# A change to a kernel

A Trainium2 kernel in raw Bass. Each change is traced through the code before it is run; then its result is given, and at the end why.

## The inputs

From the reference program:

~~~python
kernel_name = 'mk_rec_standalone_d1_rec_r8_3c8f42'
~~~

The reference program's inputs, by name, type and shape:

~~~text
r_dense: float32 [2048, 13]
r_sparse_idx: int32 [2048, 26]
L0_rec_emb: float32 [26, 12500, 64]
L0_rec_Wb0: float32 [13, 512]
L0_rec_bb0: float32 [512]
L0_rec_Wb1: float32 [512, 256]
L0_rec_bb1: float32 [256]
L0_rec_Wb2: float32 [256, 64]
L0_rec_bb2: float32 [64]
L0_rec_Wt0: float32 [415, 512]
L0_rec_bt0: float32 [512]
L0_rec_Wt1: float32 [512, 256]
L0_rec_bt1: float32 [256]
L0_rec_Wt2: float32 [256, 1]
L0_rec_bt2: float32 [1]
~~~

## The kernel

This version passes the check below. Parts that the changes do not touch are left out, as marked.

~~~python
from contextlib import ExitStack
import concourse.bass as bass
from concourse import mybir
import numpy as np
ALU = mybir.AluOpType
ACT = mybir.ActivationFunctionType
F32 = mybir.dt.float32
I32 = mybir.dt.int32
U8 = mybir.dt.uint8
P = 128
BATCH = 2048
TABLES = 26
VOCAB = 12500
DIM = 64
DENSE = 13
B0, B1 = 512, 256
T0, T1 = 512, 256
STEP = 2 * P
STEPS = BATCH // STEP
CHUNK = 4 * P
CHUNKS = BATCH // CHUNK
FIRST_CHUNKS = CHUNKS // 2
VECS = TABLES + 1
DSLOT = TABLES
SLOTS = 32
DELTAS = (VECS - 1) // 2
WRAP = VECS + DELTAS
PAIR_TILES = 3
PAIR_ROWS = DELTAS * VECS // PAIR_TILES
D_ROWS = DIM + 1
BOTTOM_LOADS = 7
RUNS = [(t, min(4, TABLES - t)) for t in range(0, TABLES, 4)]
NR = len(RUNS)
FETCHED = TABLES - 1
GATHERED = [min(n, FETCHED - t) for t, n in RUNS]
HEAD = 4
HEAD_COLS = 2 * RUNS[HEAD][0]
STEP_COLS = 2 * FETCHED
ROW_BYTES = 4 * DIM
PARTS = 4
PART = P // PARTS
PACE = 11
# ... lines 43 to 56 stand in the diff
        for i in range(VECS):
            j = (i + delta) % VECS
            hi, lo = max(i, j), min(i, j)
            tile, row = divmod((delta - 1) * VECS + i, PAIR_ROWS)
            order[tile, row] = DIM + hi * (hi - 1) // 2 + lo
    order[PAIR_TILES, 0:DIM] = np.arange(DIM)
    order[PAIR_TILES, DIM] = DIM + DELTAS * VECS
    return order
def build(nc, x, idx, fetch_idx, emb, wb0, bb0, wb1, bb1, wb2, bb2, wt0, wt1, bt1, wt2, bt2, out):
    emb_rows = emb.rearrange("t v d -> (t v) d")
    emb_bytes = emb.rearrange("t v d -> (t v d)").bitcast(U8)
    with ExitStack() as ctx:
        def sb(name, shape, dt=F32):
            return ctx.enter_context(nc.sbuf_tensor(name, shape, dt))
        def ps(name, shape):
            return ctx.enter_context(nc.psum_tensor(name, shape, F32))
        def sem(name):
            return ctx.enter_context(nc.semaphore(name))
        wb0_sb = sb("wb0_sb", [DENSE, B0])
        wb1_sb = sb("wb1_sb", [P, B0 // P, B1])
        wb2_sb = sb("wb2_sb", [P, B1 // P, DIM])
        wt0_sb = sb("wt0_sb", [P, PAIR_TILES + 1, T0])
        wt1_sb = sb("wt1_sb", [P, T0 // P, T1])
        bb0_sb = sb("bb0_sb", [P, B0 // P])
        bb1_sb = sb("bb1_sb", [P, B1 // P])
        bb2_sb = sb("bb2_sb", [DIM, 1])
        bt1_sb = sb("bt1_sb", [1, T1])
        wt2_sb = sb("wt2_sb", [P, T1])
        bt2_sb = sb("bt2_sb", [P, 1])
        ident = sb("ident", [P, P])
        ones = sb("ones", [P, P])
        idx_raw = sb("idx_raw", [P, IDX_COLS], I32)
# ... lines 89 to 94 stand in the diff
        late_fetch_base = sb("late_fetch_base", [2 * PARTS, PART], I32)
        fetched = sb("fetched", [P, STEPS, 2 * DIM])
        x_t = sb("x_t", [DENSE, BATCH])
        hb0 = sb("hb0", [P, B0 // P, CHUNK])
        hb1 = sb("hb1", [P, B1 // P, CHUNK])
        d_all = sb("d_all", [DIM, BATCH])
        d_t = sb("d_t", [D_ROWS, 2, P])
        rows = sb("rows", [P, TABLES, 2 * DIM])
        vecs_st = sb("vecs_st", [P, P, SLOTS])
        vecs_mv = sb("vecs_mv", [P, P, 2, VECS])
        gram_s = [sb(f"gram_s{u}", [P, WRAP * SLOTS]) for u in range(2)]
        feat = sb("feat", [P, 2, DELTAS * VECS])
        feat_t = sb("feat_t", [PAIR_ROWS, 2, PAIR_TILES, P])
        ht0_t = sb("ht0_t", [P, T0 // P, P])
        ht1_w = sb("ht1_w", [P, T1])
        logits = sb("logits", [P, 2 * STEPS])
        probs = sb("probs", [P, 2 * STEPS])
        ps_turn = [ps(f"ps_turn{b}", [P, 4, P]) for b in range(2)]
        ps_gram = ps("ps_gram", [P, 2, 512])
# ... lines 114 to 122 left out
        table_ready = sem("table_ready")
        ident_ready = sem("ident_ready")
        pads_ready = sem("pads_ready")
        idx_done = sem("idx_done")
# ... lines 127 to 135 stand in the diff
        fetch_landed = [[sem(f"fetch_landed{h}_{i}") for i in range(STEPS)] for h in range(2)]
        late_fetch_landed = sem("late_fetch_landed")
        late_fetch_base_ready = sem("late_fetch_base_ready")
        fetched_moved = sem("fetched_moved")
# ... lines 140 to 145 left out
        d_placed = sem("d_placed")
        d_copied = sem("d_copied")
        vecs_act = sem("vecs_act")
        vecs_dve = sem("vecs_dve")
# ... lines 150 to 168 left out
        ps_b0 = [ps_gram[:, 0, :], ps_gram[:, 1, :], ps_feat[0][:, :, :].rearrange("p a c -> p (a c)"),
                 ps_feat[1][:, :, :].rearrange("p a c -> p (a c)")]
        ps_b2 = ps_turn[0][0:DIM, :, :].rearrange("p a c -> p (a c)")
# ... lines 172 to 179 left out
        def turned_rows(r):
            first, n = RUNS[r]
            bank = ps_turn[r % 2]
            yield vecs_st[:, :, first:first + n].rearrange("p c t -> p t c"), bank[:, 0:n, :]
            for h in range(2):
                part = slice(DIM * h, DIM * (h + 1))
# ... lines 186 to 204 stand in the diff
                min_val=0, max_val=(TABLES * VOCAB - 1) * ROW_BYTES,
                skip_runtime_bounds_check_because="the indices were clamped to their table on the chip")
            return places
        def landing(i, h, p):
            return fetched[p:p + 1, i, h * DIM:(h + 1) * DIM].bitcast(U8)
        turned_tiles = [bank[0:PAIR_ROWS, 0, :] for bank in (ps_feat[1], ps_turn[0], ps_turn[1])]
        def unrolled_last(k):
            lo, hi = TILE_DELTAS[k:k + 2]
            return (feat[:, 1, lo * VECS:hi * VECS].rearrange("p (e i) -> p e i", e=hi - lo),
                    bass.AP(gram_s[1], SLOTS * (lo + 1), [[WRAP * SLOTS, P], [SLOTS, hi - lo], [SLOTS + 1, VECS]]))
        def keep_pace(engine, part):
            i, n = divmod(PACE * part, STEP_COLS)
            i, r = divmod(i * NR + min(n // 8, NR - 1) - 1, NR)
            if i >= 0:
                engine.wait_ge(rows_landed[r], (i + 1) * (32 * GATHERED[r]))
        def unrolled_pairs(u):
            return (feat[:, u, :].rearrange("p (e i) -> p e i", e=DELTAS),
                    bass.AP(gram_s[u], SLOTS, [[WRAP * SLOTS, P], [SLOTS, DELTAS], [SLOTS + 1, VECS]]))
        block = ctx.enter_context(nc.Block())
        @block.sync
        def _(sp):
            sp.dma_start(idx_raw[:, 0:STEP_COLS], idx[:, 0:STEP_COLS]).then_inc(idx_loaded, 16)
            sp.dma_start(fetch_raw[:, :], fetch_idx).then_inc(fetch_idx_loaded, 16)
            sp.dma_start(idx_raw[:, STEP_COLS:], idx[:, STEP_COLS:]).then_inc(idx_rest_loaded, 16)
            sp.dma_start(wb0_sb[:, :], wb0).then_inc(bottom_loaded, 16)
            sp.dma_start(wb1_sb[:, :, :], wb1.rearrange("(k p) n -> p k n", p=P)).then_inc(bottom_loaded, 16)
            sp.dma_start(wb2_sb[:, :, :], wb2.rearrange("(k p) n -> p k n", p=P)).then_inc(bottom_loaded, 16)
            sp.dma_start(wt0_sb[:, :, :], wt0.rearrange("k p n -> p k n")).then_inc(top_loaded, 16)
            sp.dma_start(wt1_sb[:, :, :], wt1.rearrange("(k p) n -> p k n", p=P)).then_inc(top_loaded, 16)
            sp.wait_ge(fetch_done, 5)
            for i in range(STEPS):
                for q in range(PARTS):
                    keep_pace(sp, i * PARTS + q)
                    places = load_places(mybir.EngineType.SP, 0, q, i)
                    for j in range(PART):
                        sp.dma_start(landing(i, 0, q * PART + j), emb_bytes[bass.ds(places[j], ROW_BYTES)])\
                            .then_inc(fetch_landed[0][i], 16)
            sp.wait_ge(rows_turned, STEPS * NR)
            for jj in range(4):
# ... lines 244 to 274 stand in the diff
                    for r in range(lo, hi):
# ... lines 276 to 297 stand in the diff
                for m in range(B0 // P):
                    nc.tensor.matmul(ps_b0[m], wb0_sb[:, m * P:(m + 1) * P], x_t[:, bass.ds(c * CHUNK, CHUNK)],
                                     start=True, stop=True).then_inc(b0_summed, 1)
            def bottom_12(c, last=False):
                pe.wait_ge(b0_relu, c + 1)
                for m in range(B1 // P):
                    for k in range(B0 // P):
                        summed = nc.tensor.matmul((ps_t0, ps_t1)[m][:, :], wb1_sb[:, k, m * P:(m + 1) * P],
                                                  hb0[:, k, :], start=(k == 0), stop=(k == B0 // P - 1))
                    summed.then_inc(b1_summed, 1)
                if not last:
                    bottom_0(c + 1)
                pe.wait_ge(b1_relu, c + 1)
                for k in range(B1 // P):
                    summed = nc.tensor.matmul(ps_b2, wb2_sb[:, k, :], hb1[:, k, :],
                                              start=(k == 0), stop=(k == B1 // P - 1))
                summed.then_inc(b2_summed, 1)
            def turn(i, r):
                first, n = RUNS[r]
                pe.wait_ge(rows_landed[r], (i + 1) * (32 * GATHERED[r]))
                if r == NR - 1:
                    pe.wait_ge(fetched_moved, i + 1)
                if r >= 2:
                    pe.wait_ge(vecs_dve, i * NR + (r - 1))
# ... lines 322 to 353 stand in the diff
                    pe.wait_ge(d_placed, i + 1)
                else:
                    pe.wait_ge(gram_turned, i * 4 + 2)
                for b in range(2):
                    for g in range(HALF // 2):
                        for v in range(4):
                            c = 64 * u + 16 * v + b * (HALF // 2) + g
                            summed = nc.tensor.matmul(
                                ps_gram[32 * v:32 * v + 32, b, g * 2 * VECS:(g + 1) * 2 * VECS],
                                vecs_st[:, c, :], vecs_mv[:, c, :, :].rearrange("p h t -> p (h t)"),
# ... lines 364 to 399 stand in the diff
                    nc.tensor.matmul(ps_feat[1][:, 2:4, :].rearrange("p a c -> p (a c)"), wt1_sb[:, 0, 0:P], wt1_sb[:, 0, :],
                                     start=True, stop=True)
            def turn_feat_last():
                pe.wait_ge(first_tile_packed, 1)
                nc.tensor.transpose(turned_tiles[0], feat[:, 1, 0:PAIR_ROWS], ident[:, :]).then_inc(first_tile_turned, 1)
                pe.wait_ge(feat_packed, STEPS * 2)
                nc.tensor.transpose(turned_tiles[1], feat[:, 1, PAIR_ROWS:2 * PAIR_ROWS], ident[:, :]).then_inc(feat_turned, 1)
                pe.wait_ge(last_tile_packed, 1)
                nc.tensor.transpose(turned_tiles[2], feat[:, 1, 2 * PAIR_ROWS:], ident[:, :]).then_inc(last_tile_turned, 1)
            def top_0_d_last(m):
                if m % 2 == 0:
                    pe.wait_ge((t0_low, t0_high)[m // 2], STEPS * 2 - 1)
                nc.tensor.matmul(top_0_blocks_last(m // 2)[:, m % 2, :], wt0_sb[0:D_ROWS, PAIR_TILES, m * P:(m + 1) * P],
                                 d_t[:, 1, :], start=(m % 2 == 0), stop=False)
            def top_0_last(k, m):
                last = k == PAIR_TILES - 1
                summed = nc.tensor.matmul(top_0_blocks_last(m // 2)[:, m % 2, :], wt0_sb[0:PAIR_ROWS, k, m * P:(m + 1) * P],
                                          feat_t[:, 1, k, :], start=False, stop=(last and m % 2 == 1))
                if last and m % 2 == 1:
                    summed.then_inc(t0_summed, 1)
            def turn_feat(i, u):
                pe.wait_ge(feat_packed, i * 2 + u + 1)
                for k in range(PAIR_TILES):
                    turned = nc.tensor.transpose(ps_feat[u][0:PAIR_ROWS, k, :],
                                                 feat[:, u, k * PAIR_ROWS:(k + 1) * PAIR_ROWS], ident[:, :])
                turned.then_inc(feat_turned, 1)
            def top_0(i, u, blocks=range(T0 // P)):
                for m in blocks:
                    if m == 0 and u == 0:
                        pe.wait_ge(d_copied, i + 1)
# ... lines 430 to 435 left out
                    for k in range(PAIR_TILES):
                        summed = nc.tensor.matmul(top_0_blocks(u, m // 2)[:, m % 2, :],
                                                  wt0_sb[0:PAIR_ROWS, k, m * P:(m + 1) * P],
                                                  feat_t[:, u, k, :], start=False, stop=(k == PAIR_TILES - 1))
                    if m % 2 == 1:
                        summed.then_inc(t0_summed, 1)
            def top_1_bias(i, u):
                if u == 1:
                    pe.wait_ge(logit_ready, i * 2 + 1)
                nc.tensor.matmul(ps_t1[:, 0:T1], ones[0:1, :], bt1_sb[:, :], start=True, stop=False)
            def top_1_sum(i, u):
                for k in range(T0 // P):
                    if k == 0:
                        pe.wait_ge(t0_low, i * 2 + u + 1)
                    if k == 2:
                        pe.wait_ge(t0_high, i * 2 + u + 1)
                    summed = nc.tensor.matmul(ps_t1[:, 0:T1], ht0_t[:, k, :], wt1_sb[:, k, :],
                                              start=False, stop=(k == T0 // P - 1))
                summed.then_inc(t1_summed, 1)
            def top_1(i, u):
                top_1_bias(i, u)
                top_1_sum(i, u)
# ... lines 458 to 470 left out
            def land(i, turn_run):
# ... lines 472 to 475 left out
                top_1(i - 1, 0)
# ... lines 477 to 479 left out
                top_1(i - 1, 1)
# ... lines 481 to 486 left out
                turn_feat(i, 0)
                turn_feat(i, 1)
            def last_step():
                i = STEPS - 1
# ... lines 491 to 525 stand in the diff
                for m in range(T0 // P):
                    top_0_last(0, m)
                pe.wait_ge(feat_moved, STEPS * 2)
# ... lines 529 to 533 left out
                top_1_sum(i, 1)
# ... lines 535 to 540 left out
            pe.wait_ge(top_loaded, 16 * 5)
            with pe.Fori(1, STEPS - 1) as i:
                step(i)
# ... lines 544 to 560 stand in the diff
                act.wait_ge(rest_turned, 1)
                nc.scalar.activation(*unrolled_last(2), ACT.Copy).then_inc(last_tile_packed, 1)
# ... lines 563 to 575 stand in the diff
            def move_feat(i, u):
                act.wait_ge(feat_turned, i * 2 + u + 1)
                nc.scalar.activation(feat_t[:, u, :, :], ps_feat[u][0:PAIR_ROWS, 0:PAIR_TILES, :],
                                     ACT.Copy).then_inc(feat_moved, 1)
            def relu_top(i, u, blocks=None):
                act.wait_ge(t0_summed, i * 4 + 2 * u + 1)
                nc.scalar.activation(ht0_t[:, 0:2, :], blocks or top_0_blocks(u, 0), ACT.Relu).then_inc(t0_low, 1)
# ... lines 583 to 604 stand in the diff
            act.dma_start(x_t[:, :], x).then_inc(bottom_loaded, 16)
            act.dma_start(bb0_sb[:, :], bb0).then_inc(bottom_loaded, 16)
            act.dma_start(bb1_sb[:, :], bb1).then_inc(bottom_loaded, 16)
# ... lines 608 to 614 left out
            for i in range(STEPS):
                for q in range(PARTS):
                    keep_pace(act, i * PARTS + q)
                    places = load_places(mybir.EngineType.Activation, 1, q, i)
                    for j in range(PART):
                        act.dma_start(landing(i, 1, q * PART + j), emb_bytes[bass.ds(places[j], ROW_BYTES)])\
# ... lines 621 to 629 left out
        def _(dve):
            def bottom_0(c):
                for m in range(B0 // P):
                    dve.wait_ge(b0_summed, c * 4 + m + 1)
                    moved = nc.vector.tensor_scalar(hb0[:, m, :], ps_b0[m], bb0_sb[:, m:m + 1], 0.0, ALU.add, ALU.max)
                moved.then_inc(b0_relu, 1)
            def bottom_12(c, last=False):
                for m in range(B1 // P):
                    dve.wait_ge(b1_summed, c * 2 + m + 1)
                    moved = nc.vector.tensor_scalar(hb1[:, m, :], (ps_t0, ps_t1)[m][:, :], bb1_sb[:, m:m + 1], 0.0,
                                                    ALU.add, ALU.max)
                moved.then_inc(b1_relu, 1)
# ... lines 642 to 644 left out
                nc.vector.tensor_scalar(d_all[:, bass.ds(c * CHUNK, CHUNK)], ps_b2, bb2_sb[:, 0:1], 0.0,
                                        ALU.add, ALU.max).then_inc(d_ready, 1)
            def place_d(i):
                for h in range(2):
                    d = d_all[:, bass.ds(i * STEP + h * P, P)]
                    part = slice(DIM * h, DIM * (h + 1))
                    nc.vector.tensor_copy(vecs_st[part, :, DSLOT], d)
                    placed = nc.vector.tensor_copy(vecs_mv[part, :, h, DSLOT], d)
                placed.then_inc(d_placed, 1)
            def copy_d(i):
                d = d_all[:, bass.ds(i * STEP, STEP)]
                nc.vector.tensor_copy(d_t[0:DIM, :, :].rearrange("d u (c h) -> d u c h", h=2),
                                      d.rearrange("d (h u c) -> d u c h", h=2, u=2)).then_inc(d_copied, 1)
            def move_fetched(i):
                for h in range(2):
                    dve.wait_ge(fetch_landed[h][i], 16 * P)
                dve.wait_ge(rows_turned, i * NR + NR)
                nc.vector.tensor_copy(rows[:, FETCHED, :], fetched[:, i, :]).then_inc(fetched_moved, 1)
            def spread(i, r):
                dve.wait_ge(rows_turned, i * NR + r + 1 + NR)
                for to, source in turned_rows(r):
                    moved = nc.vector.tensor_copy(to, source)
# ... lines 667 to 676 stand in the diff
            def move_feat_last():
                dve.wait_ge(first_tile_turned, 1)
                nc.vector.tensor_copy(feat_t[:, 1, 0, :], turned_tiles[0]).then_inc(first_tile_moved, 1)
                dve.wait_ge(last_tile_turned, 1)
                nc.vector.tensor_copy(feat_t[:, 1, 2, :], turned_tiles[2]).then_inc(last_tile_moved, 1)
            def turn_gram_last():
                dve.wait_ge(gram_summed, STEPS * 2)
                wrapped = gram_s[1][:, VECS * SLOTS:WRAP * SLOTS]
                n = TILE_DELTAS[1]
                nc.vector.transpose(gram_s[1][:, 0:VECS * SLOTS], unit_products(VECS)).then_inc(gram_turned, 1)
                nc.vector.transpose(wrapped[:, 0:n * SLOTS], unit_products(n)).then_inc(gram_turned, 1)
                nc.vector.transpose(wrapped[:, n * SLOTS:], unit_products(DELTAS)[:, n:]).then_inc(rest_turned, 1)
            def turn_gram(i, u):
                dve.wait_ge(gram_summed, i * 2 + u + 1)
                nc.vector.transpose(gram_s[u][:, 0:VECS * SLOTS], unit_products(VECS)).then_inc(gram_turned, 1)
                nc.vector.transpose(gram_s[u][:, VECS * SLOTS:WRAP * SLOTS], unit_products(DELTAS))\
# ... lines 693 to 703 left out
            def relu_high(i, u, blocks=None):
                dve.wait_ge(t0_summed, i * 4 + 2 * u + 2)
                nc.vector.tensor_scalar(ht0_t[:, 2:4, :], blocks or top_0_blocks(u, 1), 0.0, None, ALU.max)\
                    .then_inc(t0_high, 1)
            def logit(i, u):
                dve.wait_ge(t1_summed, i * 2 + u + 1)
                nc.vector.scalar_tensor_tensor(out=ht1_w[:, :], in0=ps_t1[:, 0:T1], scalar=0.0, in1=wt2_sb[:, :],
                                               op0=ALU.max, op1=ALU.mult,
                                               accum_out=logits[:, bass.ds(i * 2 + u, 1)]).then_inc(logit_ready, 1)
# ... lines 713 to 719 left out
            def first_step():
# ... lines 721 to 725 left out
                for c in range(FIRST_CHUNKS, CHUNKS):
                    bottom_12(c, last=(c == CHUNKS - 1))
# ... lines 728 to 730 left out
                spread(0, NR - 1)
                products(0)
            def step(i):
                spread(i, 0)
                place_d(i)
                relu_low(i - 1, 0)
                relu_high(i - 1, 0)
# ... lines 738 to 741 left out
                relu_high(i - 1, 1)
# ... lines 743 to 745 left out
                copy_d(i)
                move_fetched(i)
                spread(i, 5)
                spread(i, 6)
# ... lines 750 to 784 stand in the diff
                nc.vector.tensor_scalar(neg, raw, 0, VOCAB, ALU.is_lt, ALU.mult).then_inc(idx_done, 1)
                dve.wait_ge(idx_done, n * 2 + 1)
                nc.vector.scalar_tensor_tensor(out=raw, in0=raw, scalar=VOCAB - 1, in1=neg,
# ... lines 788 to 794 stand in the diff
                    nc.vector.scalar_tensor_tensor(out=idx_row[:, a:b], in0=idx_raw[:, a:b], scalar=0, in1=idx_base[:, a:b],
                                                   op0=ALU.max, op1=ALU.add).then_inc(idx_ready, 1)
                if n == 0:
                    raw, neg, at = fetch_raw[:, :], fetch_neg[:, :], fetch_at[:, :]
                    dve.wait_ge(fetch_idx_loaded, 16)
                    nc.vector.tensor_scalar(neg, raw, 0, VOCAB, ALU.is_lt, ALU.mult).then_inc(fetch_done, 1)
                    dve.wait_ge(fetch_done, 1)
                    nc.vector.scalar_tensor_tensor(out=raw, in0=raw, scalar=VOCAB - 1, in1=neg,
                                                   op0=ALU.min, op1=ALU.add).then_inc(fetch_done, 1)
                    dve.wait_ge(fetch_done, 2)
                    most = STEPS * PART
                    nc.vector.tensor_scalar(neg[:, 0:most], raw[:, 0:most], 0, FETCHED * VOCAB, ALU.max, ALU.add)\
                        .then_inc(fetch_done, 1)
                    dve.wait_ge(late_fetch_base_ready, 1)
                    nc.vector.scalar_tensor_tensor(out=neg[:, most:], in0=raw[:, most:], scalar=0, in1=late_fetch_base[:, :],
                                                   op0=ALU.max, op1=ALU.add).then_inc(fetch_done, 1)
                    dve.wait_ge(fetch_done, 4)
                    nc.vector.tensor_scalar(at, neg, ROW_BYTES, None, ALU.mult).then_inc(fetch_done, 1)
            nc.vector.memset(vecs_mv[:, :, :, :], 0.0).then_inc(pads_ready, 1)
            nc.vector.memset(vecs_st[:, :, VECS:SLOTS], 0.0).then_inc(pads_ready, 1)
            nc.vector.memset(d_t[DIM:D_ROWS, :, :], 1.0).then_inc(pads_ready, 1)
# ... lines 816 to 826 left out
def kernel(**inputs):
    import concourse.bacc as bacc
    from concourse.bass_utils import run_bass_kernel_spmd as run
    def get(name):
# ... lines 831 to 850 stand in the diff
        "bb0": np.ascontiguousarray(get("L0_rec_bb0").reshape(B0 // P, P).T),
        "wb1": get("L0_rec_Wb1"),
        "bb1": np.ascontiguousarray(get("L0_rec_bb1").reshape(B1 // P, P).T),
        "wb2": get("L0_rec_Wb2"),
        "bb2": get("L0_rec_bb2").reshape(DIM, 1),
        "wt0": wt0_rows[top_row_order()],
        "wt1": get("L0_rec_Wt1"),
        "bt1": get("L0_rec_bt1").reshape(1, T1),
        "wt2": get("L0_rec_Wt2").reshape(T1),
        "bt2": get("L0_rec_bt2").reshape(1),
# ... lines 861 to 864 left out
    out = nc.dram_tensor("out_0", (BATCH,), F32, kind="ExternalOutput").ap()
# ... lines 866 to 868 left out
~~~

## The check

Each version is built for the chip and then run in the instruction-level simulator with its race detector on. The run must end, and the outputs must be finite and agree with the reference within bounds. A version can fail by a data race, a semaphore race, a deadlock, NaN or inf, wrong values, a read of memory that it has not written, or a refusal by the build. The simulator fills memory that was never written with NaN and refuses most reads of bytes that still belong to an earlier tile. The race detector takes semaphore waits and drains, with what follows from them, as order. Queue order serves between TensorE's matmuls and transposes, except in the row-tile case below; on another engine it does not order a compute instruction's write after an earlier compute instruction's read, whatever the distance. It also counts as data races, when nothing orders them, two engines on one PSUM bank and 32-partition quadrant, reads included; two matmuls from different row tiles of one tiling mode into one bank and quadrant; and two Pool instructions in which different Q7 cores both read or both write the same 16 partitions, the cores being counted from each operand's start partition. A wait on an engine's compute instruction covers its earlier compute instructions. Most reads of SBUF or PSUM bytes last written under another tensor's name are refused, padding included.

## Change 1, to the kernel above

~~~diff
--- before.py
+++ after.py
@@ -43,14 +43,17 @@
 HALF = 16
 LATE = 4 * HEAD
 LATE_N = 8
-LATE_TILES = LATE_N // 4
-QUARTERS = 4
+CHUNKED = 4
+CHUNK_C = 64 // CHUNKED
+COPIED_L, COPIED_H = 2, 0
+PAIRED_RUNS = NR - 1
+LAST_RUNS = [(0, r) for r in range(NR)] + [(1, r) for r in range(LATE // 4)]
+LAST_NR = len(LAST_RUNS)
+LAST_COLS = (STEPS - 1) * STEP_COLS
+LAST_TABLE_COLS = LAST_COLS + 8 * PAIRED_RUNS
+LATE_COLS = LAST_TABLE_COLS + 2
+IDX_COLS = LATE_COLS + 2 * CHUNKED
 TILE_DELTAS = (0, (PAIR_ROWS + VECS - 1) // VECS, (2 * PAIR_ROWS + VECS - 1) // VECS, DELTAS)
-COPIED_Q, COPIED_K = 2, 0
-LATE_RUNS = [(q, k) for q in range(QUARTERS) for k in range(LATE_TILES)]
-LAST_RUNS = [(0, r) for r in range(NR)] + [(1, NR - 1)] + [(1, r) for r in range(HEAD)]
-LAST_NR = len(LAST_RUNS)
-IDX_COLS = STEPS * STEP_COLS + QUARTERS * LATE_TILES
 def top_row_order():
     order = np.full((PAIR_TILES + 1, P), DIM + DELTAS * VECS + 1, np.int64)
     for delta in range(1, DELTAS + 1):
@@ -89,6 +92,8 @@
         idx_neg = sb("idx_neg", [P, IDX_COLS], I32)
         idx_base = sb("idx_base", [P, IDX_COLS], I32)
         idx_row = sb("idx_row", [P, IDX_COLS], I32)
+        late_tables = sb("late_tables", [P, 32], I32)
+        late_tables_t = sb("late_tables_t", [P, 32], I32)
         fetch_raw = sb("fetch_raw", [2 * PARTS, (STEPS + 1) * PART], I32)
         fetch_neg = sb("fetch_neg", [2 * PARTS, (STEPS + 1) * PART], I32)
         fetch_at = sb("fetch_at", [2 * PARTS, (STEPS + 1) * PART], I32)
@@ -127,9 +132,12 @@
         idx_ready = sem("idx_ready")
         gathers_begun = sem("gathers_begun")
         rows_landed = [sem(f"rows_landed{r}") for r in range(NR)]
-        rows_landed_last = [[sem(f"rows_landed_last{h}_{r}") for r in range(NR)] for h in range(2)]
-        late_landed = [sem(f"late_landed{n}") for n in range(len(LATE_RUNS))]
-        late_base_ready = sem("late_base_ready")
+        rows_landed_last = [[sem(f"rows_landed_last{u}_{r}") for r in range(NR)] for u in range(2)]
+        late_landed = [sem(f"late_landed{n}") for n in range(CHUNKED)]
+        pair_base_ready = sem("pair_base_ready")
+        last_base_ready = sem("last_base_ready")
+        late_tables_ready = sem("late_tables_ready")
+        late_tables_turned = sem("late_tables_turned")
         rows_turned = sem("rows_turned")
         fetch_idx_loaded = sem("fetch_idx_loaded")
         fetch_done = sem("fetch_done")
@@ -186,19 +194,29 @@
                 yield vecs_mv[part, :, h, first:first + n].rearrange("p c t -> p t c"), bank[part, 0:n, :]
         def unit_products(n):
             return ps_gram[:, :, 0:HALF * VECS].rearrange("p b (c v) -> p v b c", v=VECS)[:, 0:n]
-        def turned_half(k):
-            h, r = LAST_RUNS[k]
-            first, n = RUNS[r]
-            part = slice(DIM * h, DIM * (h + 1))
-            return vecs_st[part, :, first:first + n].rearrange("p c t -> p t c"), ps_turn[k % 2][part, 0:n, :]
-        def late_rows(q, k):
-            return rows[:, LATE + LATE_TILES * q + k, :]
+        def turned_last(k):
+            u, r = LAST_RUNS[k]
+            if r == NR - 1:
+                yield from turned_rows(r)
+                return
+            cs, ts = slice(64 * u, 64 * (u + 1)), slice(4 * r, 4 * r + 4)
+            bank = ps_turn[k % 2][:, 0:2, :].rearrange("p j (t c) -> p (j t) c", t=2)
+            yield vecs_st[:, cs, ts].rearrange("p c t -> p t c"), bank
+            for h in range(2):
+                part = slice(DIM * h, DIM * (h + 1))
+                yield vecs_mv[part, cs, h, ts].rearrange("p c t -> p t c"), bank[part]
+        def late_rows(l):
+            return rows[:, LATE + 1 + 2 * l, :]
         def turned_late(l):
-            q, k = LATE_RUNS[l]
-            u, g = q // 2, 8 * (q % 2)
-            to = vecs_st[DIM:2 * DIM, :, LATE + 4 * k:LATE + 4 * (k + 1)].rearrange("p (u v g) t -> p u g t v", u=2, v=4)
-            return (to[:, u, g:g + 8].rearrange("p g t v -> p t v g"),
-                    ps_turn[(LAST_NR + l) % 2][DIM:2 * DIM, 0, :].rearrange("p (t v g) -> p t v g", t=4, v=4))
+            b, gh = divmod(l, 2)
+            def of_chunk(vecs):
+                return vecs.rearrange("p (v b e g) t -> p b e t v g", v=4, b=2, e=2)[:, b, gh]
+            bank = ps_turn[(LAST_NR + l) % 2][:, 0, :].rearrange("p (t v g) -> p t v g", t=LATE_N, v=4)
+            ts = slice(LATE, LATE + LATE_N)
+            yield of_chunk(vecs_st[:, 64:, ts]), bank
+            for h in range(2):
+                part = slice(DIM * h, DIM * (h + 1))
+                yield of_chunk(vecs_mv[part, 64:, h, ts]), bank[part]
         def load_places(engine, h, q, i):
             _, places = nc.values_load_multi_w_load_instructions(
                 fetch_at[h * PARTS + q:h * PARTS + q + 1, i * PART:(i + 1) * PART], engines=(engine,),
@@ -244,31 +262,37 @@
                 places = load_places(mybir.EngineType.SP, 0, jj, STEPS)
                 for j in range(PART):
                     p = jj * PART + j
-                    sp.dma_start(late_rows(COPIED_Q, COPIED_K)[p:p + 1, DIM:].bitcast(U8),
+                    sp.dma_start(late_rows(COPIED_L)[p:p + 1, COPIED_H * DIM:(COPIED_H + 1) * DIM].bitcast(U8),
                                  emb_bytes[bass.ds(places[j], ROW_BYTES)]).then_inc(late_fetch_landed, 16)
             sp.wait_ge(probs_ready, 1)
             sp.dma_start(out.rearrange("(p n) -> p n", p=P), probs[:, :]).then_inc(out_stored, 16)
             sp.wait_ge(out_stored, 16)
         @block.gpsimd
         def _(pool):
-            nc.gpsimd.iota(idx_base[:, 0:STEPS * STEP_COLS], [[0, STEPS], [VOCAB, FETCHED], [0, 2]], base=0,
+            nc.gpsimd.iota(idx_base[:, 0:LAST_COLS], [[0, STEPS - 1], [VOCAB, FETCHED], [0, 2]], base=0,
                            channel_multiplier=0).then_inc(base_ready, 1)
             pool.wait_ge(filled, 1)
             nc.gpsimd.affine_select(out=ident[:, :], in_=ones[:, :], pattern=[[-1, P]], compare_op=ALU.is_equal,
                                     fill=0.0, base=0, channel_multiplier=1).then_inc(ident_ready, 1)
-            nc.gpsimd.iota(late_fetch_base[:, :], [[0, PART]], base=(LATE + 4 * COPIED_K) * VOCAB,
-                           channel_multiplier=VOCAB).then_inc(late_fetch_base_ready, 1)
+            nc.gpsimd.iota(late_fetch_base[:, :], [[VOCAB, 2], [0, CHUNK_C]], base=LATE * VOCAB,
+                           channel_multiplier=2 * VOCAB).then_inc(late_fetch_base_ready, 1)
+            nc.gpsimd.iota(idx_base[:, LAST_COLS:LAST_TABLE_COLS], [[2 * VOCAB, 2 * PAIRED_RUNS], [0, 4]],
+                           base=0, channel_multiplier=0).then_inc(pair_base_ready, 1)
             pool.sem_inc(rows_turned, NR)
             parts = ((0, HEAD // 2), (HEAD // 2, HEAD), (HEAD, NR))
             def begin(i, lo, hi):
                 pool.wait_ge(idx_ready, 3 if i else 1 + (lo >= HEAD))
                 pool.wait_ge(rows_turned, i * NR + hi)
                 pool.sem_inc(gathers_begun, 1)
-            def gather(i, t, h, landed):
-                c = i * STEP_COLS + 2 * t + h
-                nc.gpsimd.indirect_dma_start(
-                    rows[:, t, h * DIM:(h + 1) * DIM], None, emb_rows,
-                    bass.IndirectOffsetOnAxis(idx_row[:, c:c + 1], 0)).then_inc(landed, 16)
+            def gather(c, to, landed):
+                nc.gpsimd.indirect_dma_start(to, None, emb_rows,
+                                             bass.IndirectOffsetOnAxis(idx_row[:, c:c + 1], 0)).then_inc(landed, 16)
+            def half(slot, h):
+                return rows[:, slot, h * DIM:(h + 1) * DIM]
+            def gather_pairs(u, r):
+                for j in (2 * r, 2 * r + 1):
+                    for h in range(2):
+                        gather(LAST_COLS + 4 * j + 2 * u + h, half(2 * j + u, h), rows_landed_last[u][r])
             for i in range(STEPS - 1):
                 for lo, hi in parts:
                     begin(i, lo, hi)
@@ -276,22 +300,19 @@
                         first = RUNS[r][0]
                         for t in range(first, first + GATHERED[r]):
                             for h in range(2):
-                                gather(i, t, h, rows_landed[r])
+                                gather(i * STEP_COLS + 2 * t + h, half(t, h), rows_landed[r])
             for lo, hi in parts:
                 begin(STEPS - 1, lo, hi)
-                for r in range(lo, hi):
-                    first = RUNS[r][0]
-                    for t in range(first, first + GATHERED[r]):
-                        gather(STEPS - 1, t, 0, rows_landed_last[0][r])
-            for h, r in LAST_RUNS[NR:]:
-                first = RUNS[r][0]
-                for t in range(first, first + GATHERED[r]):
-                    gather(STEPS - 1, t, h, rows_landed_last[h][r])
-            for l, (q, k) in enumerate(LATE_RUNS):
-                if (q, k) != (COPIED_Q, COPIED_K):
-                    c = STEPS * STEP_COLS + k * QUARTERS + q
-                    nc.gpsimd.indirect_dma_start(late_rows(q, k)[:, DIM:], None, emb_rows,
-                                                 bass.IndirectOffsetOnAxis(idx_row[:, c:c + 1], 0)).then_inc(late_landed[l], 16)
+                for r in range(lo, min(hi, PAIRED_RUNS)):
+                    gather_pairs(0, r)
+            for h in range(2):
+                gather(LAST_TABLE_COLS + h, half(FETCHED - 1, h), rows_landed_last[0][NR - 1])
+            for r in range(LATE // 4):
+                gather_pairs(1, r)
+            for l in range(CHUNKED):
+                for h in range(2):
+                    if (l, h) != (COPIED_L, COPIED_H):
+                        gather(LATE_COLS + 2 * l + h, late_rows(l)[:, h * DIM:(h + 1) * DIM], late_landed[l])
         @block.tensor
         def _(pe):
             def bottom_0(c):
@@ -322,32 +343,31 @@
                 for j in range(n):
                     turned = nc.tensor.transpose(ps_turn[r % 2][:, j, :], rows[:, first + j, :], ident[:, :])
                 turned.then_inc(rows_turned, 1)
+            def wait_spread(k):
+                pe.wait_ge(vecs_act, k + 1)
+                pe.wait_ge(vecs_dve, (STEPS - 1) * NR + k + 1)
             def turn_last(k):
-                h, r = LAST_RUNS[k]
-                first, n = RUNS[r]
-                pe.wait_ge(rows_landed_last[h][r], 16 * GATHERED[r])
+                u, r = LAST_RUNS[k]
                 if r == NR - 1:
+                    pe.wait_ge(rows_landed_last[u][r], 32)
                     pe.wait_ge(fetched_moved, STEPS)
-                if k >= 2 and k % 2 == 0:
-                    pe.wait_ge(vecs_act, k // 2)
-                if k >= 2 and k % 2 == 1:
-                    pe.wait_ge(vecs_dve, (STEPS - 1) * NR + k // 2)
-                cols = DIM * (h + 1)
-                for j in range(n):
-                    turned = nc.tensor.transpose(ps_turn[k % 2][0:cols, j, :], rows[:, first + j, 0:cols], ident[:, :])
+                else:
+                    pe.wait_ge(rows_landed_last[u][r], 64)
+                if k >= 2:
+                    wait_spread(k - 2)
+                for j in range(2):
+                    slot = FETCHED - 1 + j if r == NR - 1 else 4 * r + 2 * j + u
+                    turned = nc.tensor.transpose(ps_turn[k % 2][:, j, :], rows[:, slot, :], ident[:, :])
                 turned.then_inc(rows_turned, 1)
             def turn_late(l):
-                q, tile = LATE_RUNS[l]
                 k = LAST_NR + l
-                if (q, tile) == (COPIED_Q, COPIED_K):
+                if l == COPIED_L:
+                    pe.wait_ge(late_landed[l], 16)
                     pe.wait_ge(late_fetch_landed, 16 * P)
                 else:
-                    pe.wait_ge(late_landed[l], 16)
-                if k % 2 == 0:
-                    pe.wait_ge(vecs_act, k // 2)
-                else:
-                    pe.wait_ge(vecs_dve, (STEPS - 1) * NR + k // 2)
-                nc.tensor.transpose(ps_turn[k % 2][:, 0, :], late_rows(q, tile), ident[:, :]).then_inc(rows_turned, 1)
+                    pe.wait_ge(late_landed[l], 32)
+                wait_spread(k - 2)
+                nc.tensor.transpose(ps_turn[k % 2][:, 0, :], late_rows(l), ident[:, :]).then_inc(rows_turned, 1)
             def gram(i, u):
                 if u == 0:
                     pe.wait_ge(vecs_dve, (i + 1) * NR)
@@ -364,36 +384,28 @@
                                 start=True, stop=True)
                 summed.then_inc(gram_summed, 1)
             def gram_last():
-                i = STEPS - 1
-                pe.wait_ge(vecs_act, (NR + 1) // 2)
-                pe.wait_ge(vecs_dve, i * NR + NR // 2)
+                wait_spread(NR - 1)
                 pe.wait_ge(d_placed, STEPS)
-                for u in range(2):
-                    for g in range(HALF):
-                        for v in range(4):
-                            c = 64 * u + 16 * v + g
-                            summed = nc.tensor.matmul(
-                                ps_gram[32 * v:32 * v + 32, u, g * VECS:(g + 1) * VECS],
-                                vecs_st[0:DIM, c, :], vecs_st[0:DIM, c, 0:VECS],
-                                start=True, stop=True, tile_position=(0, 32 * v))
+                for b in range(2):
+                    for g in range(HALF // 2):
+                        summed = gram_of(0, b, g)
                 summed.then_inc(gram_summed, 1)
-            def gram_quarter(q, lo=0, hi=8):
-                if q == 0:
+            def gram_of(u, b, g):
+                for v in range(4):
+                    c = 64 * u + 16 * v + b * (HALF // 2) + g
+                    summed = nc.tensor.matmul(
+                        ps_gram[32 * v:32 * v + 32, b, g * 2 * VECS:(g + 1) * 2 * VECS],
+                        vecs_st[:, c, :], vecs_mv[:, c, :, :].rearrange("p h t -> p (h t)"),
+                        start=True, stop=True)
+                return summed
+            def gram_chunk(l):
+                if l == 0:
                     pe.wait_ge(gram_turned, (STEPS - 1) * 4 + 2)
-                if lo == 0:
-                    done = LAST_NR + LATE_TILES * (q + 1)
-                    pe.wait_ge(vecs_act, (done + 1) // 2)
-                    pe.wait_ge(vecs_dve, (STEPS - 1) * NR + done // 2)
-                part = slice(DIM, 2 * DIM)
-                u = q // 2
-                for g in range(8 * (q % 2) + lo, 8 * (q % 2) + hi):
-                    for v in range(4):
-                        c = 64 * u + 16 * v + g
-                        summed = nc.tensor.matmul(
-                            ps_gram[32 * v:32 * v + 32, u, g * VECS:(g + 1) * VECS],
-                            vecs_st[part, c, :], vecs_st[part, c, 0:VECS],
-                            start=True, stop=True, tile_position=(DIM, 32 * v))
-                if q == QUARTERS - 1:
+                wait_spread(LAST_NR + l)
+                b, gh = divmod(l, 2)
+                for g in range(4 * gh, 4 * gh + 4):
+                    summed = gram_of(1, b, g)
+                if l == CHUNKED - 1:
                     summed.then_inc(gram_summed, 1)
             def stay_busy(n):
                 for _ in range(n):
@@ -491,35 +503,31 @@
                 land(i, turn_last)
                 gram_last()
                 turn_last(7)
-                turn_last(8)
                 turn_feat(i, 0)
                 top_0(i, 0, blocks=range(0, 2))
-                turn_last(9)
+                turn_last(8)
                 top_0(i, 0, blocks=range(2, 4))
-                top_1_bias(i, 0)
-                turn_last(10)
-                top_1_sum(i, 0)
+                top_1(i, 0)
                 for m in range(T0 // P):
                     top_0_d_last(m)
-                turn_last(11)
+                turn_last(9)
+                stay_busy(6)
+                turn_last(10)
                 top_1_bias(i, 1)
                 turn_late(0)
+                stay_busy(2)
+                gram_chunk(0)
+                stay_busy(2)
                 turn_late(1)
+                stay_busy(2)
+                gram_chunk(1)
+                turn_late(2)
+                stay_busy(2)
+                gram_chunk(2)
                 stay_busy(1)
-                gram_quarter(0)
-                stay_busy(1)
-                turn_late(2)
                 turn_late(3)
                 stay_busy(1)
-                gram_quarter(1)
-                turn_late(4)
-                turn_late(5)
-                stay_busy(1)
-                turn_late(6)
-                gram_quarter(2, 0, 4)
-                turn_late(7)
-                gram_quarter(2, 4, 8)
-                gram_quarter(3)
+                gram_chunk(3)
                 stay_busy(4)
                 turn_feat_last()
                 pe.wait_ge(first_tile_moved, 1)
@@ -544,17 +552,14 @@
             last_step()
         @block.scalar
         def _(act):
-            def place_d_last():
-                for h in range(2):
-                    placed = nc.scalar.activation(vecs_st[DIM * h:DIM * (h + 1), :, DSLOT],
-                                                  d_all[:, bass.ds((STEPS - 1) * STEP + h * P, P)], ACT.Copy)
-                placed.then_inc(d_placed, 1)
             def spread_last(k):
                 act.wait_ge(rows_turned, STEPS * NR + k + 1)
-                nc.scalar.activation(*turned_half(k), ACT.Copy).then_inc(vecs_act, 1)
+                to, source = next(turned_last(k))
+                nc.scalar.activation(to, source, ACT.Copy).then_inc(vecs_act, 1)
             def spread_late(l):
                 act.wait_ge(rows_turned, STEPS * NR + LAST_NR + l + 1)
-                nc.scalar.activation(*turned_late(l), ACT.Copy).then_inc(vecs_act, 1)
+                to, source = next(turned_late(l))
+                nc.scalar.activation(to, source, ACT.Copy).then_inc(vecs_act, 1)
             def pack_last():
                 act.wait_ge(gram_turned, STEPS * 4)
                 nc.scalar.activation(*unrolled_last(0), ACT.Copy).then_inc(first_tile_packed, 1)
@@ -563,13 +568,6 @@
             def move_feat_last():
                 act.wait_ge(feat_turned, STEPS * 2)
                 nc.scalar.activation(feat_t[:, 1, 1, :], turned_tiles[1], ACT.Copy).then_inc(feat_moved, 1)
-            def copy_d_last():
-                d = d_all[:, bass.ds((STEPS - 1) * STEP, STEP)]
-                for h in range(2):
-                    copied = nc.scalar.activation(
-                        d_t[0:DIM, h, :].rearrange("d (v u g) -> d v u g", v=4, u=2),
-                        d[:, h * P:(h + 1) * P].rearrange("d (u v g) -> d v u g", u=2, v=4), ACT.Copy)
-                copied.then_inc(d_copied, 1)
             def pack(i, u):
                 act.wait_ge(gram_turned, i * 4 + 2 * u + 2)
                 nc.scalar.activation(*unrolled_pairs(u), ACT.Copy).then_inc(feat_packed, 1)
@@ -583,22 +581,23 @@
             def last_step():
                 i = STEPS - 1
                 spread_last(0)
-                place_d_last()
                 relu_top(i - 1, 0)
+                spread_last(1)
                 spread_last(2)
                 relu_top(i - 1, 1)
+                spread_last(3)
                 spread_last(4)
-                copy_d_last()
+                spread_last(5)
                 spread_last(6)
                 pack(i, 0)
+                spread_last(7)
                 move_feat(i, 0)
+                relu_top(i, 0)
                 spread_last(8)
-                relu_top(i, 0)
+                spread_last(9)
                 spread_last(10)
-                spread_late(0)
-                spread_late(2)
-                spread_late(4)
-                spread_late(6)
+                for l in range(CHUNKED):
+                    spread_late(l)
                 pack_last()
                 move_feat_last()
                 relu_top(i, 1, top_0_blocks_last(0))
@@ -667,10 +666,14 @@
                 moved.then_inc(vecs_dve, 1)
             def spread_last(k):
                 dve.wait_ge(rows_turned, STEPS * NR + k + 1)
-                nc.vector.tensor_copy(*turned_half(k)).then_inc(vecs_dve, 1)
+                for to, source in list(turned_last(k))[1:]:
+                    moved = nc.vector.tensor_copy(to, source)
+                moved.then_inc(vecs_dve, 1)
             def spread_late(l):
                 dve.wait_ge(rows_turned, STEPS * NR + LAST_NR + l + 1)
-                nc.vector.tensor_copy(*turned_late(l)).then_inc(vecs_dve, 1)
+                for to, source in list(turned_late(l))[1:]:
+                    moved = nc.vector.tensor_copy(to, source)
+                moved.then_inc(vecs_dve, 1)
             def pack_last():
                 dve.wait_ge(rest_turned, 1)
                 nc.vector.tensor_copy(*unrolled_last(1)).then_inc(feat_packed, 1)
@@ -750,35 +753,47 @@
                 products(i)
             def last_step():
                 i = STEPS - 1
+                spread_last(0)
+                place_d(i)
+                relu_high(i - 1, 0)
                 spread_last(1)
-                relu_high(i - 1, 0)
+                spread_last(2)
                 logit(i - 1, 0)
+                relu_high(i - 1, 1)
                 spread_last(3)
-                relu_high(i - 1, 1)
+                spread_last(4)
                 logit(i - 1, 1)
+                copy_d(i)
                 move_fetched(i)
                 spread_last(5)
+                spread_last(6)
                 turn_gram(i, 0)
                 spread_last(7)
-                spread_last(9)
+                spread_last(8)
                 relu_high(i, 0)
                 logit(i, 0)
-                spread_last(11)
-                spread_late(1)
-                spread_late(3)
-                spread_late(5)
-                spread_late(7)
+                spread_last(9)
+                spread_last(10)
+                for l in range(CHUNKED):
+                    spread_late(l)
                 turn_gram_last()
                 pack_last()
                 move_feat_last()
                 relu_high(i, 1, top_0_blocks_last(1))
                 logit(i, 1)
             nc.vector.memset(ones[:, :], 1.0).then_inc(filled, 1)
-            for jj in range(4):
-                for k in range(LATE_TILES):
-                    c = STEPS * STEP_COLS + k * QUARTERS
-                    nc.vector.memset(idx_base[32 * jj:32 * (jj + 1), c:c + QUARTERS], (LATE + 4 * k + jj) * VOCAB)\
-                        .then_inc(late_base_ready, 1)
+            for n in range(4):
+                for jj in range(2):
+                    nc.vector.memset(late_tables[32 * n:32 * (n + 1), CHUNK_C * jj:CHUNK_C * (jj + 1)],
+                                     (LATE + 2 * n + jj) * VOCAB).then_inc(late_tables_ready, 1)
+            nc.vector.memset(idx_base[:, LAST_TABLE_COLS:LATE_COLS], (FETCHED - 1) * VOCAB).then_inc(last_base_ready, 1)
+            dve.wait_ge(late_tables_ready, 8)
+            nc.vector.transpose(late_tables_t[:, :], late_tables[:, :]).then_inc(late_tables_turned, 1)
+            dve.wait_ge(late_tables_turned, 1)
+            nc.vector.tensor_copy(idx_base[:, LATE_COLS:], late_tables_t[:, 0:2 * CHUNKED]).then_inc(last_base_ready, 1)
+            dve.wait_ge(pair_base_ready, 1)
+            upper = idx_base[64:, LAST_COLS:LAST_TABLE_COLS]
+            nc.vector.tensor_scalar(upper, upper, VOCAB, None, ALU.add).then_inc(last_base_ready, 1)
             for n, (lo, hi) in enumerate(((0, STEP_COLS), (STEP_COLS, IDX_COLS))):
                 raw, neg = idx_raw[:, lo:hi], idx_neg[:, lo:hi]
                 dve.wait_ge((idx_loaded, idx_rest_loaded)[n], 16)
@@ -788,7 +803,7 @@
                                                op0=ALU.min, op1=ALU.add).then_inc(idx_done, 1)
                 dve.wait_ge(idx_done, n * 2 + 2)
                 if n == 1:
-                    dve.wait_ge(late_base_ready, 4 * LATE_TILES)
+                    dve.wait_ge(last_base_ready, 3)
                 if n == 0:
                     dve.wait_ge(base_ready, 1)
                 for a, b in ((lo, HEAD_COLS), (HEAD_COLS, hi)) if n == 0 else ((lo, hi),):
@@ -831,20 +846,18 @@
         return np.ascontiguousarray(inputs[name])
     wt0_rows = np.concatenate([get("L0_rec_Wt0"), get("L0_rec_bt0").reshape(1, T0),
                                np.zeros((1, T0), np.float32)])
-    def by_step(a, axes, last_axes):
-        most = a.reshape(4, 16, 2, STEPS, 2, -1).transpose(axes)
-        last = a.reshape(4, 2, 16, STEPS, 2, -1).transpose(last_axes)
-        at = axes.index(3)
-        return np.concatenate([most.take(range(STEPS - 1), at), last.take([STEPS - 1], at)], at)
-    idx = by_step(get("r_sparse_idx"), (4, 0, 1, 3, 5, 2), (1, 0, 2, 3, 5, 4)).reshape(P, STEPS, TABLES, 2)
-    late_idx = idx[:, STEPS - 1, LATE:LATE + LATE_N, 1].reshape(2, 4, 2, 8, LATE_TILES, 4)
-    late_idx = late_idx.transpose(5, 1, 3, 4, 0, 2).reshape(P, QUARTERS * LATE_TILES)
+    def by_step(a, axes):
+        return a.reshape(4, 16, 2, STEPS, 2, -1).transpose(axes)
+    idx = by_step(get("r_sparse_idx"), (4, 0, 1, 3, 5, 2)).reshape(P, STEPS, TABLES, 2)
+    last = idx[:, STEPS - 1]
+    pair_idx = last[:, 0:FETCHED - 1].reshape(2, 64, 2 * PAIRED_RUNS, 2, 2).transpose(3, 1, 2, 0, 4).reshape(P, -1)
+    late_idx = last[64:, LATE:LATE + LATE_N].reshape(4, 2, 2, 4, LATE_N, 2).transpose(4, 0, 3, 1, 2, 5).reshape(P, -1)
     fetch_idx = idx[:, :, FETCHED, :].reshape(PARTS, PART, STEPS, 2).transpose(3, 0, 2, 1).reshape(2 * PARTS, STEPS * PART)
     late_fetch_idx = np.zeros((2 * PARTS, PART), np.int32)
-    late_fetch_idx[0:4] = late_idx[:, COPIED_K * QUARTERS + COPIED_Q].reshape(4, PART)
+    late_fetch_idx[0:4] = late_idx[:, 2 * COPIED_L + COPIED_H].reshape(4, PART)
     arrays = {
-        "x": by_step(get("r_dense"), (5, 3, 2, 4, 0, 1), (5, 3, 4, 1, 0, 2)).reshape(DENSE, BATCH),
-        "idx": np.concatenate([np.ascontiguousarray(idx[:, :, 0:FETCHED, :]).reshape(P, STEPS * STEP_COLS), late_idx], 1),
+        "x": np.ascontiguousarray(by_step(get("r_dense"), (5, 3, 2, 4, 0, 1))).reshape(DENSE, BATCH),
+        "idx": np.concatenate([idx[:, 0:STEPS - 1, 0:FETCHED].reshape(P, LAST_COLS), pair_idx, last[:, FETCHED - 1], late_idx], 1),
         "fetch_idx": np.concatenate([fetch_idx, late_fetch_idx], 1),
         "emb": get("L0_rec_emb"),
         "wb0": get("L0_rec_Wb0"),
~~~

### Trace

1. The diff in order.
 - Constants: `CHUNKED = 4`, `CHUNK_C = 16`, `PAIRED_RUNS = 6`, `LAST_NR = 11`, `LAST_COLS = 350`, `LAST_TABLE_COLS = 398`, `LATE_COLS = 400`, `IDX_COLS = 408`.
 - SBUF: two new `[128, 32]` int32 tensors, `late_tables` and `late_tables_t`.
 - Semaphores: `late_landed` shrinks to 4; `pair_base_ready`, `last_base_ready`, `late_tables_ready` and `late_tables_turned` are new.
 - Views: `turned_last` and `turned_late` become generators of one `vecs_st` copy and two `vecs_mv` copies each.
 - SP: the copied late half is now half 0 of slot 21.
 - Pool: new iotas, paired gathers, late gathers.
 - PE: `wait_spread`, and new `turn_last`, `turn_late`, `gram_last`, `gram_chunk`, and a new order in the last step.
 - ACT: takes the first copy of every spread and drops `place_d_last` and `copy_d_last`.
 - DVE: takes the other two copies, plus `place_d` and `copy_d`, and builds the new bases.
 - Host: new index layouts.

2. Index columns. The host concatenates 350 + 48 + 2 + 8 = 408, which equals `IDX_COLS`. `pair_idx` puts table parity t and column c at partition 64t + c, and column 4j + 2u + h. The base there is `2 * VOCAB` times j from iota, and partitions 64 and up get `+ VOCAB`, so the table is 2j + t. The gather column `LAST_COLS + 4 * j + 2 * u + h` agrees, and the slot is 2j + u. For r = 0, u = 0 the slots are 0 and 2; for r = 5 they are 20 and 22. `turn_last` reads `4 * r + 2 * j + u`, the same slots. The last-table columns 398 and 399 have base 24 * VOCAB, and `FETCHED - 1` is 24.

3. Late base. Do the memsets fill all of `late_tables` before the transpose? n = 0..3 and jj = 0..1 cover 32 partitions by 16 columns each, eight increments, and `dve.wait_ge(late_tables_ready, 8)` follows. After 32x32 block transposes, partition p holds table 16 + 2(p // 32) + (p % 32) // 16 = 16 + p // 16. `late_idx` has partition (t, v, g) = 16t + 4v + g, so t = p // 16. The copy waits for `late_tables_turned`, and the in-place add waits for `pair_base_ready`. Three `last_base_ready` increments meet `wait_ge(last_base_ready, 3)`. The SP version, with iota `[[VOCAB, 2], [0, 16]]` and channel step 2 * VOCAB, gives 16 + 2jj + j // 16 for p = 32jj + j, the same table. These bytes are all written before use.

4. Gather counts and slot reuse. Each paired run with r < 6 receives four gathers, 64 in all, and the wait is 64. The r = 6 run receives 32 and waits for 32. Late l = 0, 1, 3 receive 32 each; l = 2 receives 16 from Pool and 16 * 128 from SP, as `turn_late` waits. Late slots 17, 19, 21 and 23 are disjoint from even slots and from the odd slots 1..15. `begin` for the third part waits `rows_turned` 49 + 7 = 56, so step 6 has read every slot. SP waits 56 too. Slots are safe.

5. Geometry of the products. For chunk l = 2b + e, `turned_late` writes c = 64 + 16v + 8b + 4e + g. `gram_chunk` uses c = 64 + 16v + 8b + g with g from 4e to 4e + 3, so the sets agree. Output columns g * 54 .. g * 54 + 53 end at 432, matching `HALF * VECS`. The last step now has the ordinary layout, partition 32v + 2c + h, which matches `copy_d` and the `by_step` order. Values look right.

6. Could the last step deadlock? PE turn k waits for both engines' spread k - 2. `gram_last` needs `vecs_act` 7 and `vecs_dve` 56; ACT has done spreads 0..6 and DVE 49 + 7. `turn_last(7)` needs spread 5, and `turn_last(8)` needs spread 6. DVE's `spread_last(8)` stands before `relu_high(i, 0)`, but turn 8 precedes only the high blocks, so it does not need that relu. `turn_late(3)` needs spread 12, already waited for by `gram_chunk(1)`. `gram_turned` reaches 30 from `turn_gram(7, 0)` and 32 at the end, while `gram_summed` reaches 15 and 16. No cycle shows in the printed lines; part of `land` is left out.

7. Overwriting of `ps_turn`: turn k into bank k % 2 waits for `vecs_act >= k - 1` and `vecs_dve >= 49 + k - 1`, so both readers of turn k - 2 are finished. `turn_feat_last` writes the two banks after `gram_chunk(3)` waited for spread 14 on both engines. PE against readers is closed.

8. What about the two readers against each other? ACT's instruction for k = 0 is:
 `act.wait_ge(rows_turned, STEPS * NR + k + 1)`, then `to, source = next(turned_last(k))`, then an activation Copy.
 Its source is `ps_turn[0][:, 0:2, :]`, all 128 partitions. DVE has the same threshold, 57, and runs `for to, source in list(turned_last(k))[1:]`, whose sources are `bank[0:64]` and `bank[64:128]` of the same `ps_turn[0]`. Both engines become ready on the same transpose increment.

9. Is there any ordering between those reads? ACT's spread increments `vecs_act`, which in the printed code only PE waits for. DVE's increments `vecs_dve`, likewise waited for by PE. Neither engine waits for the other between 57 and its read. The order could come indirectly only through PE, and PE's `wait_spread(0)` comes at turn 2, after both reads. `relu_top(i - 1, 0)` and `relu_high(i - 1, 0)` follow the spreads on their queues and add nothing.

10. Could different quadrants save it? ACT reads quadrants 0..3. DVE's first copy reads quadrants 0 and 1, its second 2 and 3. All overlap in one bank. The Trainium skill's PSUM page says two engines on one bank and quadrant at once collide, ScalarE read with VectorE read included, and colliding reads return wrong data. The check counts such pairs as races even when both only read.

11. Middle and end trips. At k = 6 `turned_rows(6)` yields `bank[:, 0:2, :]` of `ps_turn[0]` first, for ACT, and halves of it for DVE: same pair. At l = 3, bank 14 % 2 = 0, ACT takes all partitions of `ps_turn[0][:, 0, :]` and DVE takes its halves. The old code gave each turn to one engine by parity, k even to ACT and k odd to DVE, so that split is gone in every turn.

12. Remaining places. Writes do not overlap: ACT writes `vecs_st`, DVE writes `vecs_mv` and `DSLOT`. `place_d` follows a spread wait that covers step 6's products on PE. `copy_d` follows `logit(i - 1, 1)`, whose `t1_summed` wait covers PE's earlier reads of `d_t`. SBUF grows by 256 bytes per partition. Operands are legal: int32 transpose in 32x32 blocks on VectorE, start partitions 0, 32, 64 and 96.

13. Weighing: indices, counts and layouts hold, and no refusal or hang shows. The unordered ACT and DVE reads of one `ps_turn` bank occur in all fifteen last-step spreads, whatever the schedule. The race detector is expected to report a PSUM bank conflict there first.

Verdict before the run: it fails with a data race (chance of passing: 4 in 100).

### Result

The version failed with a data race.

~~~text
PsumBankConflict: PSUM bank conflict (core 0): Activation READ(ps_turn0) and the earlier DVE READ(ps_turn0) both use PSUM bank 0, partitions 0-31, and nothing orders them: the earlier instruction is DVE instruction #338 and engine Activation is only synchronized with DVE instructions through #336.
Prior Instruction I-9487 : DVE TensorCopy wait:S[rows_turned]>=57 out=[dt.float32@vecs_mv_set:[[6912, 64], [1, 4], [54, 64]]] in=[dt.float32@ps_turn0_set:[[512, 64], [1, 256]]] 
Current Instruction I-8882 : ACT Activation wait:S[rows_turned]>=57 out=[dt.float32@vecs_st_set:[[4096, 128], [1, 4], [32, 64]]] in=[dt.float32@ps_turn0_set:[[512, 128], [1, 256]], 0, 1, 0] func=ActivationFunctionType.Copy  update:S[vecs_act]++1
~~~

## Trying a fix

Steps 8 to 10 found this. The message is k = 0: ACT's I-8882 and DVE's I-9487 both read `ps_turn0`, bank 0, both on `rows_turned` >= 57. A repair by waits must order each pair, including the late ones that step 11 names. Letting DVE wait on `vecs_act` keeps the new split of the copies.

~~~diff
--- before.py
+++ after.py
@@ -667,4 +667,5 @@
             def spread_last(k):
                 dve.wait_ge(rows_turned, STEPS * NR + k + 1)
+                dve.wait_ge(vecs_act, k + 1)
                 for to, source in list(turned_last(k))[1:]:
                     moved = nc.vector.tensor_copy(to, source)
@@ -672,4 +673,5 @@
             def spread_late(l):
                 dve.wait_ge(rows_turned, STEPS * NR + LAST_NR + l + 1)
+                dve.wait_ge(vecs_act, LAST_NR + l + 1)
                 for to, source in list(turned_late(l))[1:]:
                     moved = nc.vector.tensor_copy(to, source)
~~~

ACT's copy k raises `vecs_act` to k + 1, so DVE reads the bank after it; the bank's next write already waits for both. The new risk is a cycle. ACT's `pack(i, 0)` needs `turn_gram(i, 0)`, which DVE runs before spread 7, and `relu_top(i, 0)` needs only blocks that PE issues before turn 8. No cycle shows. What remains is a second fault hidden behind the first, likely small given the traced counts and layouts. Chance of passing: 85 in 100.

The patched version passed the check.

The run confirms that two waits on DVE end the conflict in all fifteen spreads and bring no cycle; the patched version was not run on a chip. The patch cures the fault and keeps every copy on its engine. It gives up the overlap of ACT's and DVE's reads of one turn, though ACT may still read the next turn's bank meanwhile. The hunk in `spread_late` was not tested alone.

## Why change 1 failed

The deciding rule is in the check's text and in the PSUM page of the Trainium skill: two engines on one bank and 32-partition quadrant conflict, reads included. Before the change each turn of the last step went to a single engine by parity, so no turn was read by both. On a chip, that page measures ScalarE read with VectorE read as a `PSUM_COLLISION`, with wrong data, when they overlap in time. This kernel was not run on one.

The trace in hindsight. The forecast was right. Steps 8 to 10 decided it and hold. The count of fifteen last-step spreads holds, 11 + 4, though the failing run reports only k = 0. Step 12's claim that `place_d` follows PE's step 6 products rests on the left-out lines that order `step` and `land`, and step 6 admits a gap in `land`. The patched version keeps the index layouts, gather counts, `wait_spread` and PE order, so its pass settles the doubts of steps 2 to 7 for the simulator.

To carry over. When one PSUM bank's evacuation is split between ScalarE and VectorE, check that the reads are ordered, by waits or drains or by what follows from them through another engine, or touch disjoint 32-partition quadrants; writing to different SBUF destinations does not separate the reads.
